# Reordering around the attention-to-routing boundary: tile weave, pooled matmul waits, batch statistics and the low halves of the first routing group

A Trainium2 kernel in raw Bass, reviewed for correctness before it was run.

## The reference

~~~python
import numpy as np
import jax
import jax.numpy as jnp
def _softmax(x, axis=-1):
    return jax.nn.softmax(x, axis=axis)
def _gelu(x):
    return jax.nn.gelu(x, approximate=True)
def _silu(x):
    return jax.nn.silu(x)
def _sigmoid(x):
    return jax.nn.sigmoid(x)
def _layernorm(x, axis=-1, eps=1e-05):
    m = jnp.mean(x, axis=axis, keepdims=True)
    v = jnp.var(x, axis=axis, keepdims=True)
    return (x - m) / jnp.sqrt(v + eps)
def _scatter_add(tgt, idx, src, axis=0):
    return tgt.at[idx].add(src)
def _segment_sum(src, seg, n):
    return jax.ops.segment_sum(src, seg, n)
kernel_name = 'mk_flamingo_gated_d2_seqx_r4_4bfe82'
def setup_inputs(seed: int=0):
    np.random.seed(seed)
    _w = jnp.asarray
    def _rec_inputs():
        import jax
        import jax.numpy as jnp
        _rk = jax.random.key(seed)
        x = -0.0003929 + 0.9999 * jax.random.normal(jax.random.fold_in(_rk, 1), (4, 1024, 256), jnp.float32)
        _lenS = 1024 - jax.random.randint(jax.random.fold_in(_rk, 7), (4,), 0, max(1, 1024 // 4) + 1, jnp.int32)
        _lenS2 = 77 - jax.random.randint(jax.random.fold_in(_rk, 8), (4,), 0, max(1, 77 // 4) + 1, jnp.int32)
        _ctx_1024P = jax.random.normal(jax.random.fold_in(_rk, 11), (4, 16, 256), jnp.float32)
        _ctx_1024c = jax.random.dirichlet(jax.random.fold_in(_rk, 511), 0.3 * jnp.ones((16,), jnp.float32), (4, 77))
        _ctx_1024t = jnp.einsum('bsk,bkd->bsd', _ctx_1024c, _ctx_1024P)
        _ctx_1024t = _ctx_1024t * jax.lax.rsqrt(jnp.mean(jnp.square(_ctx_1024t)) + 1e-12) * 0.953939
        ctx_1024 = 4.13588e-05 + 0.999923 * (_ctx_1024t + 0.3 * jax.random.normal(jax.random.fold_in(_rk, 611), (4, 77, 256), jnp.float32))
        _validS = jnp.arange(1024)[None, :] < _lenS[:, None]
        _validS2 = jnp.arange(77)[None, :] < _lenS2[:, None]
        _causal = jnp.tril(jnp.ones((1024, 1024), dtype=bool))
        mask_BxS2_bf0 = jnp.logical_not(jnp.ones((4, 77), dtype=bool))
        _g = jax.random.normal(jax.random.fold_in(_rk, 9001), (2, 2), jnp.float32)
        _g = jnp.sign(_g) * jnp.maximum(jnp.abs(_g), 1.0) + (_g == 0) * 1.0
        g_xattn = _g[0]
        g_ffn = _g[1]
        return (x, ctx_1024, mask_BxS2_bf0, g_xattn, g_ffn)
    x, ctx_1024, mask_BxS2_bf0, g_xattn, g_ffn = _rec_inputs()
    def _L0_xattn_setup():
        import jax, jax.numpy as jnp
        import numpy as np
        H = 256
        B = 8
        L_CHAR = 512
        L_SUB = 256
        def _linear(x, W, b):
            return jnp.einsum('blh,oh->blo', x, W) + b
        def _interp_linear(x, out_len):
            L_in = x.shape[1]
            pos = (jnp.arange(out_len, dtype=x.dtype) + 0.5) * (L_in / out_len) - 0.5
            pos = jnp.clip(pos, 0.0, L_in - 1)
            lo = jnp.floor(pos).astype(jnp.int32)
            hi = jnp.minimum(lo + 1, L_in - 1)
            w = (pos - lo.astype(x.dtype))[None, :, None]
            return x[:, lo] * (1 - w) + x[:, hi] * w
        key = jax.random.key(seed)
        ks = jax.random.split(key, 18)
        s = 0.02
        inp = {'char_emb': jax.random.normal(ks[0], (B, L_CHAR, H), jnp.float32), 'subword_emb': jax.random.normal(ks[1], (B, L_SUB, H), jnp.float32)}
        names = ['Wq_c', 'Wk_s', 'Wv_s', 'Wq_s', 'Wk_c', 'Wv_c']
        for i, n in enumerate(names):
            inp[n] = jax.random.normal(ks[2 + 2 * i], (H, H), jnp.float32) * s
            inp['b' + n[1:]] = jax.random.normal(ks[3 + 2 * i], (H,), jnp.float32) * s
        inp['Wg'] = jax.random.normal(ks[14], (H, 2 * H), jnp.float32) * s
        inp['bg'] = jax.random.normal(ks[15], (H,), jnp.float32) * s
        return inp
    _L0_xattn_all = _L0_xattn_setup()
    _L0_xattn_in = {k: v for k, v in _L0_xattn_all.items() if k in ('Wq_c', 'bq_c', 'Wk_s', 'bk_s', 'Wv_s', 'bv_s', 'Wq_s', 'bq_s', 'Wk_c', 'bk_c', 'Wv_c', 'bv_c', 'Wg', 'bg')}
    del _L0_xattn_all
    def _L0_ffn_setup():
        import jax, jax.numpy as jnp
        import numpy as np
        B, S, D, H, DOUT, E, K = (4, 512, 256, 256, 256, 8, 2)
        key = jax.random.key(seed)
        k1, k2, k3, k4 = jax.random.split(key, 4)
        x = jax.random.normal(k1, (B, S, D), dtype=jnp.float32)
        Wr = jax.random.normal(k2, (D, E), dtype=jnp.float32) * 0.02
        Wi = jax.random.normal(k3, (E, D, H), dtype=jnp.float32) * 0.02
        Wo = jax.random.normal(k4, (E, H, DOUT), dtype=jnp.float32) * 0.02
        return {'x': x, 'Wr': Wr, 'Wi': Wi, 'Wo': Wo}
    _L0_ffn_all = _L0_ffn_setup()
    _L0_ffn_in = {k: v for k, v in _L0_ffn_all.items() if k in ('Wr', 'Wi', 'Wo')}
    del _L0_ffn_all
    def _L1_xattn_setup():
        import jax, jax.numpy as jnp
        import numpy as np
        B, LX, LY, D = (32, 256, 128, 256)
        key = jax.random.key(seed)
        k1, k2, k3, k4 = jax.random.split(key, 4)
        x = jax.random.normal(k1, (B, LX, D), dtype=jnp.float32)
        y = jax.random.normal(k2, (B, LY, D), dtype=jnp.float32)
        y_mask = jnp.zeros((B, LY), dtype=bool)
        W = jax.random.normal(k3, (D, D), dtype=jnp.float32) * (1.0 / np.sqrt(D))
        b = jax.random.normal(k4, (D,), dtype=jnp.float32) * 0.01
        return {'x': x, 'y': y, 'y_mask': y_mask, 'W': W, 'b': b}
    _L1_xattn_all = _L1_xattn_setup()
    _L1_xattn_in = {k: v for k, v in _L1_xattn_all.items() if k in ('W', 'b')}
    del _L1_xattn_all
    def _L1_ffn_setup():
        import jax, jax.numpy as jnp
        import numpy as np
        D_IN, D_HID = (256, 1024)
        def _ternary(key, shape):
            return jax.random.randint(key, shape, -1, 2).astype(jnp.float32)
        def _tlin(x, w, s):
            return jnp.einsum('bsi,oi->bso', x, w) * s
        key = jax.random.key(seed)
        ks = jax.random.split(key, 12)
        inv = lambda fan: 1.0 / np.sqrt(fan).astype(np.float32)
        return {'x': jax.random.normal(ks[0], (4, 512, D_IN), dtype=jnp.float32), 'w1_w': _ternary(ks[1], (D_HID, D_IN)), 'w1_s': jax.random.uniform(ks[2], (D_HID,), dtype=jnp.float32) * inv(D_IN), 'w2_w': _ternary(ks[3], (D_HID, D_IN)), 'w2_s': jax.random.uniform(ks[4], (D_HID,), dtype=jnp.float32) * inv(D_IN), 'h1_w': _ternary(ks[5], (D_HID, D_HID)), 'h1_s': jax.random.uniform(ks[6], (D_HID,), dtype=jnp.float32) * inv(D_HID), 'h2_w': _ternary(ks[7], (D_HID, D_HID)), 'h2_s': jax.random.uniform(ks[8], (D_HID,), dtype=jnp.float32) * inv(D_HID), 'w3_w': _ternary(ks[9], (D_IN, D_HID)), 'w3_s': jax.random.uniform(ks[10], (D_IN,), dtype=jnp.float32) * inv(D_HID)}
    _L1_ffn_all = _L1_ffn_setup()
    _L1_ffn_in = {k: v for k, v in _L1_ffn_all.items() if k in ('w1_w', 'w1_s', 'w2_w', 'w2_s', 'h1_w', 'h1_s', 'h2_w', 'h2_s', 'w3_w', 'w3_s')}
    del _L1_ffn_all
    return {'x': x, 'ctx_1024': ctx_1024, 'mask_BxS2_bf0': mask_BxS2_bf0, 'g_xattn': g_xattn, 'g_ffn': g_ffn, 'L0_xattn_Wq_c': _L0_xattn_in['Wq_c'], 'L0_xattn_bq_c': _L0_xattn_in['bq_c'], 'L0_xattn_Wk_s': _L0_xattn_in['Wk_s'], 'L0_xattn_bk_s': _L0_xattn_in['bk_s'], 'L0_xattn_Wv_s': _L0_xattn_in['Wv_s'], 'L0_xattn_bv_s': _L0_xattn_in['bv_s'], 'L0_xattn_Wq_s': _L0_xattn_in['Wq_s'], 'L0_xattn_bq_s': _L0_xattn_in['bq_s'], 'L0_xattn_Wk_c': _L0_xattn_in['Wk_c'], 'L0_xattn_bk_c': _L0_xattn_in['bk_c'], 'L0_xattn_Wv_c': _L0_xattn_in['Wv_c'], 'L0_xattn_bv_c': _L0_xattn_in['bv_c'], 'L0_xattn_Wg': _L0_xattn_in['Wg'], 'L0_xattn_bg': _L0_xattn_in['bg'], 'L0_ffn_Wr': _L0_ffn_in['Wr'], 'L0_ffn_Wi': _L0_ffn_in['Wi'], 'L0_ffn_Wo': _L0_ffn_in['Wo'], 'L1_xattn_W': _L1_xattn_in['W'], 'L1_xattn_b': _L1_xattn_in['b'], 'L1_ffn_w1_w': _L1_ffn_in['w1_w'], 'L1_ffn_w1_s': _L1_ffn_in['w1_s'], 'L1_ffn_w2_w': _L1_ffn_in['w2_w'], 'L1_ffn_w2_s': _L1_ffn_in['w2_s'], 'L1_ffn_h1_w': _L1_ffn_in['h1_w'], 'L1_ffn_h1_s': _L1_ffn_in['h1_s'], 'L1_ffn_h2_w': _L1_ffn_in['h2_w'], 'L1_ffn_h2_s': _L1_ffn_in['h2_s'], 'L1_ffn_w3_w': _L1_ffn_in['w3_w'], 'L1_ffn_w3_s': _L1_ffn_in['w3_s']}
def reference(x, ctx_1024, mask_BxS2_bf0, g_xattn, g_ffn, L0_xattn_Wq_c, L0_xattn_bq_c, L0_xattn_Wk_s, L0_xattn_bk_s, L0_xattn_Wv_s, L0_xattn_bv_s, L0_xattn_Wq_s, L0_xattn_bq_s, L0_xattn_Wk_c, L0_xattn_bk_c, L0_xattn_Wv_c, L0_xattn_bv_c, L0_xattn_Wg, L0_xattn_bg, L0_ffn_Wr, L0_ffn_Wi, L0_ffn_Wo, L1_xattn_W, L1_xattn_b, L1_ffn_w1_w, L1_ffn_w1_s, L1_ffn_w2_w, L1_ffn_w2_s, L1_ffn_h1_w, L1_ffn_h1_s, L1_ffn_h2_w, L1_ffn_h2_s, L1_ffn_w3_w, L1_ffn_w3_s):
    import jax
    import jax.numpy as jnp
    def _L0_xattn_ref(char_emb, subword_emb, Wq_c, bq_c, Wk_s, bk_s, Wv_s, bv_s, Wq_s, bq_s, Wk_c, bk_c, Wv_c, bv_c, Wg, bg):
        import jax, jax.numpy as jnp
        import numpy as np
        H = 256
        B = 8
        L_CHAR = 512
        L_SUB = 256
        def _linear(x, W, b):
            return jnp.einsum('blh,oh->blo', x, W) + b
        def _interp_linear(x, out_len):
            L_in = x.shape[1]
            pos = (jnp.arange(out_len, dtype=x.dtype) + 0.5) * (L_in / out_len) - 0.5
            pos = jnp.clip(pos, 0.0, L_in - 1)
            lo = jnp.floor(pos).astype(jnp.int32)
            hi = jnp.minimum(lo + 1, L_in - 1)
            w = (pos - lo.astype(x.dtype))[None, :, None]
            return x[:, lo] * (1 - w) + x[:, hi] * w
        h = char_emb.shape[-1]
        scale = 1.0 / jnp.sqrt(jnp.asarray(h, char_emb.dtype))
        Q_char = _linear(char_emb, Wq_c, bq_c)
        K_sub = _linear(subword_emb, Wk_s, bk_s)
        V_sub = _linear(subword_emb, Wv_s, bv_s)
        scores = jnp.einsum('bqh,bkh->bqk', Q_char, K_sub) * scale
        char2sub = jnp.einsum('bqk,bkh->bqh', jax.nn.softmax(scores, axis=-1), V_sub)
        Q_sub = _linear(subword_emb, Wq_s, bq_s)
        K_char = _linear(char_emb, Wk_c, bk_c)
        V_char = _linear(char_emb, Wv_c, bv_c)
        scores2 = jnp.einsum('bqh,bkh->bqk', Q_sub, K_char) * scale
        sub2char = jnp.einsum('bqk,bkh->bqh', jax.nn.softmax(scores2, axis=-1), V_char)
        L_char = char_emb.shape[1]
        if sub2char.shape[1] != L_char:
            sub2char = _interp_linear(sub2char, L_char)
        gate_in = jnp.concatenate([char2sub, sub2char], axis=-1)
        gate = jax.nn.sigmoid(jnp.einsum('blh,oh->blo', gate_in, Wg) + bg)
        return gate * char2sub + (1 - gate) * sub2char
    def _L0_ffn_ref(x, Wr, Wi, Wo):
        import jax, jax.numpy as jnp
        import numpy as np
        B, S, D, H, DOUT, E, K = (4, 512, 256, 256, 256, 8, 2)
        b, s, d = x.shape
        e_cnt, _, h = Wi.shape
        dout = Wo.shape[2]
        xf = x.reshape(-1, d)
        T = xf.shape[0]
        probs = jax.nn.softmax(xf @ Wr, axis=-1)
        topk_p, topk_i = jax.lax.top_k(probs, K)
        mask = topk_i[:, :, None] == jnp.arange(e_cnt)[None, None, :]
        hmix = jnp.zeros((T, K, h), dtype=xf.dtype)
        for e in range(e_cnt):
            he = xf @ Wi[e]
            hmix = hmix + jnp.where(mask[:, :, e][:, :, None], he[:, None, :], 0.0)
        o = jnp.zeros((T, K, dout), dtype=xf.dtype)
        for e in range(e_cnt):
            oe = jnp.einsum('tkh,hd->tkd', hmix, Wo[e])
            o = o + jnp.where(mask[:, :, e][:, :, None], oe, 0.0)
        out = jnp.sum(o * topk_p[:, :, None], axis=1)
        return out.reshape(b, s, dout)
    def _L1_xattn_ref(x, y, y_mask, W, b):
        import jax, jax.numpy as jnp
        import numpy as np
        B, LX, LY, D = (32, 256, 128, 256)
        x_proj = jax.nn.relu(jnp.einsum('bxd,ed->bxe', x, W) + b)
        y_proj = jax.nn.relu(jnp.einsum('byd,ed->bye', y, W) + b)
        scores = jnp.einsum('bxd,byd->bxy', x_proj, y_proj)
        scores = jnp.where(y_mask[:, None, :], -jnp.inf, scores)
        att = jax.nn.softmax(scores, axis=-1)
        return jnp.einsum('bxy,byd->bxd', att, y)
    def _L1_ffn_ref(x, w1_w, w1_s, w2_w, w2_s, h1_w, h1_s, h2_w, h2_s, w3_w, w3_s):
        import jax, jax.numpy as jnp
        import numpy as np
        D_IN, D_HID = (256, 1024)
        def _ternary(key, shape):
            return jax.random.randint(key, shape, -1, 2).astype(jnp.float32)
        def _tlin(x, w, s):
            return jnp.einsum('bsi,oi->bso', x, w) * s
        h = jax.nn.silu(_tlin(x, w1_w, w1_s)) * _tlin(x, w2_w, w2_s)
        h = jax.nn.gelu(_tlin(h, h1_w, h1_s), approximate=False)
        h = jax.nn.gelu(_tlin(h, h2_w, h2_s), approximate=False)
        return _tlin(h, w3_w, w3_s)
    x = x + jnp.tanh(g_xattn[0]) * _L0_xattn_ref(_layernorm(x, axis=-1), ctx_1024, L0_xattn_Wq_c, L0_xattn_bq_c, L0_xattn_Wk_s, L0_xattn_bk_s, L0_xattn_Wv_s, L0_xattn_bv_s, L0_xattn_Wq_s, L0_xattn_bq_s, L0_xattn_Wk_c, L0_xattn_bk_c, L0_xattn_Wv_c, L0_xattn_bv_c, L0_xattn_Wg, L0_xattn_bg)
    x = x + jnp.tanh(g_ffn[0]) * _L0_ffn_ref(_layernorm(x, axis=-1), L0_ffn_Wr, L0_ffn_Wi, L0_ffn_Wo)
    x = x + jnp.tanh(g_xattn[1]) * _L1_xattn_ref(_layernorm(x, axis=-1), ctx_1024, mask_BxS2_bf0, L1_xattn_W, L1_xattn_b)
    x = x + jnp.tanh(g_ffn[1]) * _L1_ffn_ref(_layernorm(x, axis=-1), L1_ffn_w1_w, L1_ffn_w1_s, L1_ffn_w2_w, L1_ffn_w2_s, L1_ffn_h1_w, L1_ffn_h1_s, L1_ffn_h2_w, L1_ffn_h2_s, L1_ffn_w3_w, L1_ffn_w3_s)
    return x
_drawn_inputs = setup_inputs
def setup_inputs(seed=0):
    import zlib
    import numpy as np
    out = dict(_drawn_inputs(seed))
    spreads = {'g_ffn': (-1.0, 0.2)}
    factors = {}
    for name, (base, spread) in spreads.items():
        noise = np.random.default_rng([zlib.crc32(name.encode()), seed]).standard_normal(out[name].shape)
        drawn = base * np.exp(spread * noise) if base else spread * noise
        out[name] = jnp.asarray(drawn.astype(out[name].dtype))
    for name, factor in factors.items():
        out[name] = (out[name] * factor).astype(out[name].dtype)
    return out
~~~

## The kernel before

This version passed the check below.

Parts that the change does not touch are left out, as marked.

~~~python
from contextlib import ExitStack
import numpy as np
import concourse.bass as bass
from concourse import mybir
F32 = mybir.dt.float32
F32R = mybir.dt.float32r
BF16 = mybir.dt.bfloat16
I32 = mybir.dt.int32
U8 = mybir.dt.uint8
U16 = mybir.dt.uint16
ALU = mybir.AluOpType
ACT = mybir.ActivationFunctionType
X = mybir.AxisListType.X
P = 128
B, S, D, L = 4, 1024, 256, 77
KC = D // P
JT = S // P
NT = B * JT
G = 4
NG = NT // G
GN = G * P
E = 8
HID = 1024
HC = HID // P
BL = B * L
NW = (2 * KC + 2 * HC) * HID + HC * D
SLICE = 2048
REST_SLICES = (NW - HC * HID) // SLICE
NCHECK = NW // SLICE
EPS = 1e-5
FAR = -3.0e38
TAKEN = 3.0e38
SCALE = float(D) ** -0.5
LP = 96
COLS = ["bk_s", "bq_s", "bv_s", "bv_c", "bq_c", "bk_c", "b1"]
ROWS = ["bv_s", "bg", "bv_c"]
REST = ["w1", "w2", "w3", "h1"]
AW = ["Wk_sT", "Wq_sT", "Wv_sT", "W1T", "Wq_c", "Wk_c", "Wv_cT", "WgT0", "WgT1"]
EXPERTS_AFTER = {0: (0, 1), 1: (2, 3), 2: (4, 5), 3: (6,), 4: (7,)}
TILE_BEFORE = (0, 1, 4, 5, 6, 7, 8, 9)
XUPD_A = NT
STATS_A = 2 * B + B
UP_A = NT
def program(nc, d):
    ctx = ExitStack()
    with ctx:
        base = -(-nc.sbuf_base // 32) * 32
        room = {"x": (0, 32768), "small": (32768, 40960), "weights": (40960, 131072),
                "work": (131072, 212800)}
        cursor = {k: v[0] for k, v in room.items()}
        bytes_of = {U8: 1, U16: 2, BF16: 2}
        def place(region, name, shape, dt=F32, at=None):
            size = int(np.prod(shape[1:])) * bytes_of.get(dt, 4)
            size = -(-size // 32) * 32
            start = cursor[region] if at is None else at
            assert start + size <= room[region][1], (name, start + size)
            cursor[region] = start + size
            return nc.alloc_sbuf_tensor_at(name, shape, dt, offset=base + start)
        def sem(name):
            return ctx.enter_context(nc.semaphore(name))
        x = place("x", "x_residual", [P, NT, D])
        ident = place("small", "identity", [P, P])
        stat = place("small", "ln_stats", [P, JT, 6])
        agg = place("small", "ln_aggregate", [P, JT, 2])
        mv = place("small", "ln_mean_var", [P, NT, 2])
        veps = place("small", "ln_var_eps", [P, NT])
        rstd = place("small", "ln_rstd", [P, NT])
        eps_t = place("small", "eps", [P, JT])
        half_t = place("small", "minus_half", [P, JT])
        graw = place("small", "gates_raw", [P, 4])
        gt = place("small", "gates_tanh", [P, 4])
        gh = place("small", "gate_half", [P, 1])
        cols = place("small", "bias_columns", [P, len(COLS), KC])
        sc1 = place("small", "mlp_scales", [P, 4, HC])
        sc3 = place("small", "mlp_out_scale", [P, D])
        nmc = place("small", "neg_max_c", [P, G])
        ric = place("small", "inv_sum_c", [P, G])
        ones = place("small", "ones_row", [1, P])
        onec = place("small", "ones_column", [P, 1])
        lowsum = place("small", "low_half_sums", [P, NCHECK])
        lowcol = place("small", "low_half_sum", [P, 1])
        flag = place("small", "weights_not_short", [1, 1])
        wexp_h = place("weights", "expert_high", [P, KC, E * D], F32R)
        wexp_l = place("weights", "expert_low", [P, KC, E * D], F32R)
        wi_at = cursor["weights"]
# ... lines 86 to 88 left out
        KT = place("weights", "keys_T", [P, KC, BL])
        QT = place("weights", "queries_T", [P, KC, BL])
        VV = place("weights", "values_and_gate", [LP, B, 2 * D])
        IT = place("weights", "interpolation_T", [LP, S])
# ... lines 93 to 106 left out
        SS = place("weights", "sub2char_and_gate", [LP, B, 2 * D])
# ... lines 108 to 131 left out
        VT = place("work", "values_T", [P, KC, BL])
# ... lines 133 to 148 left out
        P2 = place("work", "probs_back", [L, S])
        xTh = place("work", "x_T_high", [P, 2, KC, GN], F32R, at=xt_at)
        xTl = place("work", "x_T_low", [P, 2, KC, GN], F32R)
        wr = place("work", "router", [P, KC, E])
        wrh = place("work", "router_high", [P, KC, E], F32R)
# ... lines 154 to 166 left out
        EC = place("work", "probs_c", [P, G, L], at=aw_at)
        PT = place("work", "probs_c_T", [LP, GN])
# ... lines 169 to 191 left out
        ps = ctx.enter_context(nc.psum_tensor("psum", [P, 8, 512], F32))
# ... lines 193 to 222 left out
        tp = sem("x_transposed_in_psum")
        xT_r = sem("x_transposed_saved")
        xupd = sem("x_updated")
        map_b = sem("maps_of_batch_copied")
# ... lines 227 to 235 left out
        p2t_ps = sem("probs_back_T_in_psum")
        p2t_v = sem("probs_back_T_saved")
        r2_ps = sem("pooled_in_psum")
        r2_v = sem("pooled_saved")
# ... lines 240 to 253 left out
        up_r = sem("update_ready")
        xh_r = sem("x_T_high_ready")
        rt_ps = sem("router_logits_T_in_psum")
        rt_s = sem("router_logits_T_saved")
# ... lines 258 to 277 left out
        stats_c = sem("ln_stats_c_ready")
        inv_c = sem("ln_rstd_c_ready")
        ck_r = sem("weights_slice_examined")
        rd_r = sem("weights_slice_rounded")
        part_in = sem("mlp_h2_slice_loaded")
        h2_rd = sem("mlp_h2_slice_rounded")
        fl_v = sem("low_half_sum_ready")
        fl_ps = sem("flag_in_psum")
        fl_r = sem("flag_ready")
        d1_ps = sem("mlp_first_in_psum")
        sil_r = sem("silu_ready")
        h_r = sem("gated_hidden_ready")
        d2_ps = sem("mlp_hidden_in_psum")
        g_r = sem("gelu_ready")
        hi_r = sem("hidden_high_ready")
        lo_r = sem("hidden_low_ready")
        d4_ps = sem("mlp_output_in_psum")
        def col(name, m):
            return cols[:, COLS.index(name), m:m + 1]
        def row(name):
            return rows[:, ROWS.index(name), :]
        def wa(name):
            return aw[:, AW.index(name)]
        def of(t, i, *rest):
            return t[:, bass.ds(i, 1)].rearrange("p o c -> p (o c)")
        class Steps:
            def __init__(self, eng, s):
                self.eng, self.s, self.start, self.n = eng, s, 0, 0
            def mark(self, ins):
                ins.then_inc(self.s, 1)
                self.n += 1
            def wait(self, back=0):
                self.eng.wait_ge(self.s, self.start + self.n - back)
            def link(self, ins):
                self.mark(ins)
                self.wait()
            def enter(self, i, per):
                self.first = self.start + self.n
                self.start, self.n, self.per = self.first + i * per, 0, per
            def leave(self, passes):
                assert self.n == self.per, (self.n, self.per)
                self.start, self.n = self.first + passes * self.per, 0
        def weave(c, tile, step):
            k = 0
            for i, f in enumerate(step):
                if i in TILE_BEFORE:
                    tile(c - 1, k)
                    k += 1
                f(c)
            assert k == JT
        def sum_banks(b, j):
            return (2, 3) if isinstance(b, int) and b == B - 1 else (j % 2, 2 + j % 2)
        def d_bank(c, first):
            return (4 if first else 2) + 2 * (c % 2)
        def pair_of(i):
            return 2 * (i // E) + i % 2, i % E // 2
        block = ctx.enter_context(nc.Block())
        @block.sync
        def _(sp):
            sp.dma_start(ctxT[:], d["ctxT"]).then_inc(ctx_in, 16)
            for t, n in ((cols, "cols"), (ident, "ident"), (rows, "rows"), (ctxr, "ctx"),
                         (maskT, "maskT"), (wr, "Wr"), (sc1, "scales")):
                sp.dma_start(t[:], d[n]).then_inc(small_in, 16)
            sp.dma_start(graw[:], d["gates"].partition_broadcast(P)).then_inc(small_in, 16)
            sp.dma_start(sc3[:], d["w3_s"].partition_broadcast(P)).then_inc(small_in, 16)
            sp.wait_ge(aw1_in, 16)
            for b in range(B):
                if b == 1:
                    sp.dma_start(wi[:], d["Wi"]).then_inc(exp_in, 16)
                    sp.dma_start(wo[:], d["Wo"]).then_inc(exp_in, 16)
                sp.dma_start(x[:, b * JT:(b + 1) * JT, :], d["x"][b].rearrange("(p j) c -> p j c", p=P)
                             ).then_inc(x_in[b], 16)
            sp.wait_ge(fin, NT)
            sp.wait_ge(th_r, NT)
            sp.wait_ge(xupd, NT)
            for i, examined in enumerate((0, 1, 4, 7)):
                if i:
                    sp.wait_ge(ck_r, examined)
                rows_k = SLICE // HID
                sp.dma_start(h2_part[:].rearrange("p (k c) -> p k c", k=rows_k),
                             d["h2"][:, i * rows_k:(i + 1) * rows_k, :]).then_inc(part_in, 16)
                if i == 0:
                    for n in REST:
                        sp.dma_start(mlp_f[n], d[n]).then_inc(rest_in, 16)
            sp.wait_ge(y_ps, 4 * NT)
            sp.dma_start(mlp_f["h2"], d["h2"]).then_inc(h2_in, 16)
            with sp.Fori(0, NG) as n:
                sp.wait_ge(xupd, XUPD_A + G + n * G)
                src = x[:, bass.ds(n * G, G), :]
                dst = d["out"][bass.ds(n, 1)].rearrange("o p j c -> p (o j) c")
                sp.dma_start(dst, src).then_inc(out_done, 16)
            sp.wait_ge(out_done, 16 * NG)
        N_SMALL = 9 * 16
        N_FIRST = 4
        @block.tensor
        def _(pe):
# ... lines 374 to 418 left out
                if e == 0:
                    pe.wait_ge(exp_in, 32)
                    pe.wait_ge(map_v, 6)
                if e >= 4:
                    pe.wait_ge(ex_l, e - 3)
                for m in range(KC):
                    for k in range(KC):
                        last = mm(ps[:, e % 4, m * D:(m + 1) * D], wi[:, k, e, m * P:(m + 1) * P], wo[:, k, e, :],
                                  start=(k == 0), stop=(k == KC - 1))
                last.then_inc(ex_ps, 1)
            def a_turn(c, q):
                for j in range(q * G, (q + 1) * G):
                    pe.wait_ge(xn_r, c * JT + (j + 1))
                    if j >= 2:
                        pe.wait_ge(xT_r, c * JT + (j - 1))
                    transposes(xn[:, j, :], 4 + j % 2, tp)
            def a_back_scores(c):
                pe.wait_ge(xT_r, (c + 1) * JT)
                pe.wait_ge(map_b, 2 * c + 2)
                for h in range(2):
                    for k in range(KC):
                        last = mm(ps[0:L, 6 + h, :], A2b[:, k, :], xnT[:, k, h * 512:(h + 1) * 512],
                                  start=(k == 0), stop=(k == KC - 1))
                last.then_inc(s2_ps, 1)
            def a_scores_T(c):
                for h in range(2):
                    for k in range(KC):
                        last = mm(ps[0:L, 4 + h, :], A1b[:, k, :], xnT[:, k, h * 512:(h + 1) * 512],
                                  start=(k == 0), stop=(k == KC - 1))
                    last.then_inc(s1_ps, 1)
            def a_scores(c):
                pe.wait_ge(s1_s, 2 * c + 2)
                for j in range(JT):
                    last = pe.transpose(ps[:, 4 + j // G, (j % G) * L:(j % G + 1) * L],
                                        s1s[:, j * P:(j + 1) * P], ident[0:L, 0:L])
                    if j % G == G - 1:
                        last.then_inc(s1b_ps, 1)
            def a_probs_back_T(c):
                pe.wait_ge(p2_r, 2 * c + 2)
                for j in range(JT):
                    last = pe.transpose(ps[:, 6 + j // G, (j % G) * L:(j % G + 1) * L],
                                        P2[:, j * P:(j + 1) * P], ident[0:L, 0:L])
                    if j % G == G - 1:
                        last.then_inc(p2t_ps, 1)
            def a_pool(c):
                pe.wait_ge(p2t_v, 2 * c + 2)
                for j in range(JT):
                    last = mm(ps[0:L, 6, 0:D], P2T[:, j, :], xn[:, j, :], start=(j == 0), stop=(j == JT - 1))
                last.then_inc(r2_ps, 1)
            def a_pooled_T(c):
                pe.wait_ge(r2_v, c + 1)
                for k in range(KC):
                    last = pe.transpose(ps[:, 7, k * L:(k + 1) * L], r2n[:, k * P:(k + 1) * P], ident[0:L, 0:L])
                last.then_inc(t2_ps, 1)
            def a_sub2char(c):
                pe.wait_ge(t2_v, c + 1)
                for m in range(KC):
                    for k in range(KC):
                        last = mm(ps[:, 7, m * L:(m + 1) * L], wa("Wv_cT")[:, k, m * P:(m + 1) * P], t2T[:, k, :],
                                  start=(k == 0), stop=(k == KC - 1))
                last.then_inc(st_ps, 1)
                for k in range(KC):
                    mm(ps[0:L, 6, 0:D], t2T[:, k, :], wa("Wv_cT")[:, k, :], start=(k == 0), stop=False)
                mm(ps[0:L, 6, 0:D], ones[0:1, 0:L], row("bv_c"), start=False, stop=True).then_inc(so_ps, 1)
            def a_probs_T(c):
                for q in range(2):
                    pe.wait_ge(e1n, c * JT + (q + 1) * G)
                    for j in range(G):
                        last = pe.transpose(ps[0:L, 4 + q, j * P:(j + 1) * P], E1[:, q * G + j, :], ident[:])
                    last.then_inc(p1t_ps, 1)
            def a_sub2char_gate(c):
                pe.wait_ge(st_v, 2 * c + 2)
                for m in range(KC):
                    last = mm(ps[0:L, 7, 0:D], sT[:, m, :], wa("WgT1")[:, m, :], start=(m == 0), stop=(m == KC - 1))
                last.then_inc(sg_ps, 1)
            def a_sum(b, j):
                if j == 0:
                    pe.wait_ge(p1t_v, 2 * b + 2)
                    pe.wait_ge(so_v, b + 1)
                    pe.wait_ge(sg_v, b + 1)
                if isinstance(b, int) and b == B - 1:
                    pe.wait_ge(dif_r, b * JT + j)
                elif j >= 2:
                    pe.wait_ge(dif_r, b * JT + (j - 1))
                t = slice(j * P, (j + 1) * P)
                first, second = sum_banks(b, j)
                mm(ps[:, first, :], P1T[:, t], of(VV, b), start=True, stop=False)
                mm(ps[:, first, D:2 * D], IT[:, t], SS[:, bass.ds(b, 1), D:2 * D].rearrange("p o c -> p (o c)"),
                   start=False, stop=True)
                mm(ps[:, second, 0:D], IT[:, t], SS[:, bass.ds(b, 1), 0:D].rearrange("p o c -> p (o c)"),
                   start=True, stop=True).then_inc(fin, 1)
            steps = [lambda c: a_turn(c, 0), lambda c: a_turn(c, 1), a_back_scores, a_scores_T, a_scores,
                     a_probs_back_T, a_pool, a_pooled_T, a_sub2char, a_probs_T, a_sub2char_gate]
# ... lines 512 to 519 left out
            with pe.Fori(1, B) as c:
                weave(c, a_sum, steps)
                pe.wait_ge(dif_r, c * JT)
            def b_turn(g, s, tiles, before):
                if before is not None:
                    pe.wait_ge(xupc, 1 + G * before)
                for j in tiles:
                    pe.wait_ge(xn_r, NT + 1 + j + G * g)
                    pe.wait_ge(xT_r, NT - 1 + j + G * g)
                    transposes(xn[:, s * G + j, :], j % 2, tp)
            def b_route_T(g, s):
                pe.wait_ge(xT_r, NT + G + G * g)
                n = 0
                for k in range(KC):
                    for a, c in ((xTh, wrh), (xTl, wrh), (xTh, wrl)):
                        last = mm(ps[0:E, 0, :], c[:, k, :], a[:, s, k, :], start=(n == 0), stop=(n == 3 * KC - 1))
                        n += 1
# ... lines 537 to 545 left out
            def b_experts(g, s, i):
# ... lines 547 to 549 left out
                for k in range(KC):
                    for a, c in ((xTh, wexp_h), (xTh, wexp_l), (xTl, wexp_h)):
                        last = mm(ps[:, 4 + i % 4, :], a[:, s, k, j * P:(j + 1) * P],
                                  c[:, k, pair * 2 * D:(pair + 1) * 2 * D],
# ... lines 554 to 627 left out
            def stage_d(short):
# ... lines 629 to 639 left out
                def turn(n):
                    for j in range(G):
                        pe.wait_ge(xn_r, 2 * NT + 1 + j + G * n)
                        pe.wait_ge(xT_r, 2 * NT - 1 + j + G * n)
                        transposes(xd[:, j, :], j % 2, tp)
                def hidden_ready(n, layer, k):
# ... lines 646 to 651 left out
                def group(n, ahead, first=False):
                    chain = {0: lambda: c_scores_T(NG - 1, B - 1), 1: lambda: c_scores(NG - 1),
                             3: lambda: c_probs_T(NG - 1), 5: lambda: c_attend(NG - 1, B - 1, None)}
                    pe.wait_ge(xT_r, 2 * NT + G + G * n)
                    if first:
                        pe.wait_ge(y_free, 4 * NT + 4)
# ... lines 658 to 708 left out
        def _(act):
# ... lines 710 to 722 left out
            def a_turn(c, q):
                for j in range(q * G, (q + 1) * G):
                    act.wait_ge(tp, c * JT + (j + 1))
                    act.activation(xnT[:, :, j * P:(j + 1) * P],
                                   ps[:, 4 + j % 2, 0:D].rearrange("p (k c) -> p k c", k=KC), ACT.Copy
                                   ).then_inc(xT_r, 1)
            def a_scores_T(c):
                for h in range(2):
# ... lines 731 to 773 left out
            def rest_slice(i, before):
                part = slice(i * SLICE, (i + 1) * SLICE) if isinstance(i, int) else bass.ds(i * SLICE, SLICE)
                examine(rest_raw[:, part], i, before)
                act.activation(rest_round[:, part], rest_raw[:, part], ACT.Copy).then_inc(rd_r, 1)
            def h2_slice(i, before):
                act.wait_ge(part_in, 16 * i + 16)
                examine(h2_part[:], REST_SLICES + i, before)
            def b_high(g, s, tiles):
                for j in tiles:
                    act.wait_ge(tp, NT + 1 + j + G * g)
                    act.activation(xTh[:, s, :, j * P:(j + 1) * P],
                                   ps[:, j % 2, 0:D].rearrange("p (k c) -> p k c", k=KC), ACT.Copy
                                   ).then_inc(xh_r, 1)
            def b_logits(g):
                act.wait_ge(rt_ps, g + 1)
# ... lines 789 to 854 left out
            def stage_d(short):
                def turn(n):
                    for j in range(G):
                        act.wait_ge(tp, 2 * NT + 1 + j + G * n)
                        dst, done = (xdT_h, xh_r) if short else (xdT_f, xT_r)
                        act.activation(dst[:, :, j * P:(j + 1) * P],
                                       ps[:, j % 2, 0:D].rearrange("p (k c) -> p k c", k=KC), ACT.Copy
                                       ).then_inc(done, 1)
                def high(c, full, part, ready, count):
                    if short:
                        act.wait_ge(ready, count)
                        act.activation(part[:, c, :], full[:, c, :], ACT.Copy).then_inc(hi_r, 1)
                def group(n, ahead, first=False):
# ... lines 868 to 903 left out
        def _(dve):
# ... lines 905 to 920 left out
            def normalise(tile, dst, done=xn_r):
                dve.tensor_scalar(dst, of(x, tile), mv[:, bass.ds(tile, 1), 0:1].rearrange("p o c -> p (o c)"),
                                  rstd[:, bass.ds(tile, 1)], ALU.subtract, ALU.mult).then_inc(done, 1)
            dve.memset(ones[:], 1.0).then_inc(const_ready, 1)
            dve.memset(eps_t[:], EPS).then_inc(const_ready, 1)
# ... lines 926 to 941 left out
            for n, (dst, bias) in enumerate(((KT, "bk_s"), (QT, "bq_s"), (VT, "bv_s"))):
                for m in range(KC):
                    dve.wait_ge(proj, 2 * n + m + 1)
                    dve.tensor_scalar(dst[:, m, :], ps[:, 2 * n + m, 0:BL], col(bias, m), None, ALU.add
                                      ).then_inc(proj_v, 1)
            def batch_stats(b):
                dve.wait_ge(x_in[b], 16)
                for j in range(JT):
                    measure(b * JT + j, j)
                aggregate(b * JT, JT, 0, stats)
            batch_stats(0)
            for n, dst in enumerate((A1, A2)):
                for m in range(KC):
# ... lines 955 to 964 left out
            def expert(e):
                dve.wait_ge(ex_h, e + 1)
                dve.tensor_tensor(wexp_l[:, :, e * D:(e + 1) * D], ps[:, e % 4, :].rearrange("p (m c) -> p m c", m=KC),
                                  wexp_h[:, :, e * D:(e + 1) * D].bitcast(F32), ALU.subtract).then_inc(ex_l, 1)
            dve.wait_ge(map_v, 6)
            def a_start(c):
# ... lines 971 to 976 left out
            def a_max_back(c):
                dve.wait_ge(s2_ps, c + 1)
                st.link(dve.tensor_reduce(mx2[:, 0:1], ps[0:L, 6:8, :], mybir.AxisListType.XY, ALU.max))
                st.link(dve.tensor_scalar(mx2[:, 1:2], mx2[:, 0:1], c2[:, bass.ds(c, 1)], None, ALU.add))
                dve.tensor_tensor(mx2[:, 2:3], c2[:, bass.ds(c, 1)], mx2[:, 1:2], ALU.subtract).then_inc(s2_b, 1)
            def a_max(c):
                for q in range(2):
# ... lines 984 to 987 left out
            def a_probs_back_T(c):
                for q in range(2):
                    dve.wait_ge(p2t_ps, 2 * c + (q + 1))
                    dve.tensor_copy(P2T[:, q * G:(q + 1) * G, :],
                                    ps[:, 6 + q, 0:G * L].rearrange("p (j c) -> p j c", j=G)).then_inc(p2t_v, 1)
                st.link(dve.tensor_tensor(rs2[:, 2:3], rs2[:, 0:1], rs2[:, 1:2], ALU.add))
                st.link(dve.reciprocal(rs2[:, 3:4], rs2[:, 2:3]))
# ... lines 995 to 1004 left out
                dve.tensor_copy(t2T[:], ps[:, 7, 0:KC * L].rearrange("p (k c) -> p k c", k=KC)).then_inc(t2_v, 1)
            def a_sub2char(c):
                dve.wait_ge(st_ps, c + 1)
                for m in range(KC):
                    dve.tensor_scalar(sT[:, m, :], ps[:, 7, m * L:(m + 1) * L], col("bv_c", m), None, ALU.add
                                      ).then_inc(st_v, 1)
                dve.wait_ge(so_ps, c + 1)
                dve.tensor_scalar(SS[0:L, bass.ds(c, 1), 0:D].rearrange("p o c -> p (o c)"), ps[0:L, 6, 0:D],
                                  gh[0:L, 0:1], None, ALU.mult).then_inc(so_v, 1)
            def a_sub2char_gate(c):
                dve.wait_ge(sg_ps, c + 1)
                dve.tensor_copy(SS[0:L, bass.ds(c, 1), D:2 * D].rearrange("p o c -> p (o c)"), ps[0:L, 7, 0:D]
                                ).then_inc(sg_v, 1)
            def a_sum(b, j):
                q = j % 2
                dve.wait_ge(th_r, b * JT + (j + 1))
                if j >= 2:
                    wait_alone(xupd, b * JT + (j - 1))
                dve.tensor_tensor(u1[:, q, :], ps[:, sum_banks(b, j)[0], 0:D], ssb[:, q, :], ALU.subtract
                                  ).then_inc(dif_r, 1)
                dve.wait_ge(dif_r, b * JT + (j + 1))
                st.link(dve.scalar_tensor_tensor(u1[:, q, :], th[:, q, :], 1.0, u1[:, q, :], ALU.add, ALU.mult))
                dve.scalar_tensor_tensor(u1[:, q, :], ssb[:, q, :], 2.0, u1[:, q, :], ALU.mult, ALU.add
                                         ).then_inc(up_r, 1)
                if j >= 2:
                    measure(b * JT + (j - 2), G + (j - 2) % G)
                if j == G + 1:
                    aggregate(b * JT, G, G, stats)
            def a_sum_end(b):
                for i in range(JT - 2, JT):
                    wait_alone(xupd, b * JT + (i + 1))
                    measure(b * JT + i, G + i % G)
                aggregate(b * JT + G, G, G, stats)
            def nothing(c):
                pass
            steps = [nothing, nothing, a_max_back, nothing, a_max, a_probs_back_T, a_pool, a_pooled_T,
                     a_sub2char, nothing, a_sub2char_gate]
            dve.wait_ge(inv, 1)
            a_start(0)
            for k, f in enumerate(steps):
                if k == 8:
                    dve.wait_ge(zero_ready, 4)
                f(0)
                for e in EXPERTS_AFTER.get(k, ()):
                    expert(e)
                if k in (0, 1, 3):
                    batch_stats({0: 1, 1: 2, 3: 3}[k])
            dve.wait_ge(inv, B)
            a_start(1)
            weave(1, a_sum, steps)
            with dve.Fori(2, B) as c:
                st.enter(c - 2, A_STEPS)
                a_start(c)
                a_sum_end(c - 2)
                weave(c, a_sum, steps)
            st.leave(B - 2)
            def b_norm(g, s, tiles):
                dve.wait_ge(tp, NT - G + G * g)
                for j in tiles:
                    normalise(G * g + j, xn[:, s * G + j, :])
            b_norm(0, 0, range(G))
            a_sum_end(B - 2)
            st.link(dve.tensor_copy(wrh[:], wr[:]))
            st.link(dve.tensor_tensor(wrl[:], wr[:], wrh[:].bitcast(F32), ALU.subtract))
            dve.memset(lg[:, 0:2, :], FAR).then_inc(y_free, 1)
            dve.memset(lg[:, 2:4, :], FAR).then_inc(y_free, 1)
            dve.memset(want[:, 0:2, :], FAR).then_inc(y_free, 1)
            dve.memset(want[:, 2:4, :], FAR).then_inc(y_free, 1)
            dve.wait_ge(y_free, 4)
            def b_low(g, s, tiles):
                for j in tiles:
                    dve.wait_ge(xh_r, G * g + j + 1)
                    t = slice(j * P, (j + 1) * P)
                    dve.tensor_tensor(xTl[:, s, :, t], ps[:, j % 2, 0:D].rearrange("p (k c) -> p k c", k=KC),
                                      xTh[:, s, :, t].bitcast(F32), ALU.subtract).then_inc(xT_r, 1)
            def b_route(g, s):
                dve.wait_ge(rb_ps, g + 1)
                st.mark(dve.tensor_copy(lg[:, :, 0:E], ps[:, 1, 0:G * E].rearrange("p (j e) -> p j e", j=G)))
                steps_alone()
                for j in range(G):
                    st.mark(dve.max(top[:, j, :], lg[:, j, 0:E]))
                st.wait()
                dve.tensor_tensor(lsub[:], lg[:, :, 0:E], top[:, :, 0:1].broadcast_to([P, G, E]), ALU.subtract
                                  ).then_inc(lg_r, 1)
                st.mark(dve.tensor_copy(want[:, :, 0:2], top[:, :, 0:2]))
                steps_alone()
                for j in range(G):
                    st.mark(dve.match_replace(marked[:, j, :], want[:, j, :], lg[:, j, :], TAKEN))
                dve.wait_ge(ee_r, g + 1)
                st.link(dve.tensor_reduce(sme[:], pex[:], X, ALU.add))
                st.mark(dve.scalar_tensor_tensor(pm[:], marked[:, :, 0:E], TAKEN, pex[:], ALU.is_ge, ALU.mult))
                st.link(dve.reciprocal(rie[:], sme[:]))
                st.link(dve.tensor_scalar(rig[:], rie[:], gt[:, 2:3], None, ALU.mult))
                st.link(dve.tensor_tensor(coef[:, s], pm[:], rig[:].unsqueeze(2).broadcast_to([P, G, E]), ALU.mult))
            def b_add(g, s, m):
                for h in range(2):
                    for i in (2 * m, 2 * m + 1):
                        j, pair = pair_of(i)
                        e = 2 * pair + h
                        if h == 0:
                            dve.wait_ge(y_ps, 4 * G * g + i + 1)
                            dve.wait_ge(y_free, 4 * G * g + i + 3)
                        else:
                            st.wait(back=1 - i % 2)
                        ins = dve.scalar_tensor_tensor(of(x, G * g + j), ps[:, 4 + i % 4, h * D:(h + 1) * D],
                                                       coef[:, s, j, e:e + 1], of(x, G * g + j), ALU.mult, ALU.add)
                        if h == 0:
                            st.mark(ins)
                        else:
                            ins.then_inc(y_free, 1)
            def b_measure(g, half):
                wait_alone(y_free, 4 * G * g + 4 + (half + 1) * E)
                for j in (2 * half, 2 * half + 1):
                    measure(G * g + j, j)
            def b_end(g):
                b_measure(g, 1)
                aggregate(G * g, G, 0, stats)
            def c_batch(b):
                st.link(dve.tensor_copy(mcolb[:], mcol[:, bass.ds(b, 1)]))
                dve.tensor_copy(yTb[:], ypT[:, :, bass.ds(b * L, L)]).then_inc(yb_r, 1)
# ... lines 1125 to 1127 left out
                    normalise(G * c + j, xnc[:, j, :], xnc_r)
            def c_max(c):
                dve.wait_ge(sb_ps, c + 1)
                dve.tensor_reduce(nmc[:], ps[:, 3, 0:G * L].rearrange("p (j c) -> p j c", j=G), X, ALU.max,
                                  negate=True).then_inc(mc_r, 1)
            def c_update(c):
                dve.wait_ge(o_ps, G * c + G)
                st.link(dve.reciprocal(ric[:], ps[:, 0:G, D:D + 1].rearrange("p j o -> p (j o)")))
                for j in range(G):
                    t = G * c + j
                    dve.scalar_tensor_tensor(of(x, t), ps[:, j, 0:D], ric[:, j:j + 1], of(x, t),
                                             ALU.mult, ALU.add).then_inc(xupc, 1)
            def c_stats(c):
                for j in range(G):
                    wait_alone(xupc, 2 + G * c + j)
                    measure(G * c + j, G + j)
                aggregate(G * c, G, G, stats_c)
            def bc_pass(g, s, c, b, ahead, c_before):
                steps = {m: [] for m in range(G * E // 4)}
                if ahead:
                    b_norm(g + 1, 1 - s, (0, 1))
                    steps[0].append(lambda: b_low(g + 1, 1 - s, (0, 1)))
                    steps[2].append(lambda: b_low(g + 1, 1 - s, (2, 3)))
                    steps[5].append(lambda: b_route(g + 1, 1 - s))
                if c is not None:
                    b_end(c)
                if ahead:
                    b_norm(g + 1, 1 - s, (2, 3))
                if c is not None:
                    steps[1].append(lambda: c_norm(c))
                    if b is not None:
                        steps[1].append(lambda: c_batch(b))
                    steps[4].append(lambda: c_max(c))
                    steps[6].append(lambda: c_update(c))
                steps[3].append(lambda: b_measure(g, 0))
                if c_before is not None:
                    steps[3].append(lambda: c_stats(c_before))
                for m in range(G * E // 4):
                    if c is None:
                        a_sum(B - 1, m)
                    b_add(g, s, m)
                    for step in steps[m]:
                        step()
            dve.memset(PT[64:LP], 0.0).then_inc(zero_ready, 1)
            dve.wait_ge(zero_ready, 5)
            b_low(0, 0, range(G))
            b_route(0, 0)
            bc_pass(0, 0, None, None, True, None)
            a_sum_end(B - 1)
            dve.wait_ge(inv, INV_A)
            bc_pass(1, 1, 0, 0, True, None)
            bc_pass(2, 0, 1, None, True, 0)
            with dve.Fori(1, NG // 2 - 1) as i:
                st.enter(i - 1, BC_STEPS)
                bc_pass(2 * i + 1, 1, 2 * i, i, True, 2 * i - 1)
                bc_pass(2 * i + 2, 0, 2 * i + 1, None, True, 2 * i)
            st.leave(NG // 2 - 2)
            bc_pass(NG - 1, 1, NG - 2, B - 1, False, NG - 3)
            b_end(NG - 1)
            c_norm(NG - 1)
            dve.wait_ge(ck_r, NCHECK)
            dve.tensor_reduce(lowcol[:], lowsum[:], X, ALU.add).then_inc(fl_v, 1)
            c_stats(NG - 2)
            def stage_d(short):
                def norm(n):
                    for j in range(G):
                        normalise(G * n + j, xd[:, j, :])
                def low_turn(n):
                    if short:
                        for j in range(G):
                            dve.wait_ge(xh_r, NT + G * n + j + 1)
                            t = slice(j * P, (j + 1) * P)
                            dve.tensor_tensor(xdT_l[:, :, t], ps[:, j % 2, 0:D].rearrange("p (k c) -> p k c", k=KC),
                                              xdT_h[:, :, t].bitcast(F32), ALU.subtract).then_inc(xT_r, 1)
                def low(c, full, part, rest, n_high):
                    if short:
                        dve.wait_ge(hi_r, n_high)
                        dve.tensor_tensor(rest[:, c, :], full[:, c, :], part[:, c, :].bitcast(F32), ALU.subtract
                                          ).then_inc(lo_r, 1)
                def update(n, j):
                    dve.wait_ge(d4_ps, G * n + j + 1)
                    dve.wait_ge(xupd, XUPD_A - 1 + j + G * n)
                    dve.tensor_tensor(ud[:, j % 2, :], ps[:, 2 + j, 0:D], sc3[:], ALU.mult).then_inc(up_r, 1)
                def group(n, ahead, first=False):
                    chain = {1: lambda: c_max(NG - 1), 5: lambda: c_update(NG - 1)}
                    for c in range(HC):
                        dve.wait_ge(sil_r, HC * n + c + 1)
                        dve.scalar_tensor_tensor(ha_f[:, c, :], ps[:, d_bank(c, first) + 1, :], sc1[:, 1, c:c + 1],
                                                 ha_f[:, c, :], ALU.mult, ALU.mult).then_inc(h_r, 1)
                        if c:
                            low(c - 1, ha_f, ha_h, ha_l, 3 * HC * n + c)
# ... lines 1219 to 1253 left out
        def _(pool):
# ... lines 1255 to 1289 left out
            for i in range(n_h2 // SLICE):
                part = slice(i * SLICE, (i + 1) * SLICE)
                pool.tensor_copy(h2_round[:, part], h2_raw[:, part]).then_inc(h2_rd, 1)
            invert(NT - G, G, NG, stats_c, inv_c)
# ... lines 1294 to 1298 left out
INV_A = B + 2 * B
A_STEPS = 1 + 2 + 2 + 2 + JT + JT + JT
BC_STEPS = 2 * (1 + G + 1 + G + 5 + G * E // 2 + 2 * G + 1 + 2 * G) + 1
# ... lines 1302 to 1311 left out
def kernel(**inputs):
# ... lines 1313 to 1348 left out
    d = {n: nc.dram_tensor("in_" + n, v.shape, mybir.dt.from_np(v.dtype), kind="ExternalInput").ap()
         for n, v in arrays.items()}
    d["out"] = nc.dram_tensor("out", (NG, P, G, D), F32, kind="ExternalOutput").ap()
# ... lines 1352 to 1356 left out
~~~

## The change

The change shortens stalls in the gated cross-attention stage and at its hand-over to the expert stage. One woven output tile moves from before the pooled transpose to before `a_sub2char`, and the pooling matmul starts once the first half of the transposed probabilities has been copied. The last `batch_stats` moves one step earlier. The Vector engine computes the low halves of the first routing group straight after normalising it, so the two PSUM banks used for the turn come free before the tail of batch `B - 2` is measured.

~~~diff
--- before.py
+++ after.py
@@ -36,9 +36,9 @@
 ROWS = ["bv_s", "bg", "bv_c"]
 REST = ["w1", "w2", "w3", "h1"]
 AW = ["Wk_sT", "Wq_sT", "Wv_sT", "W1T", "Wq_c", "Wk_c", "Wv_cT", "WgT0", "WgT1"]
 EXPERTS_AFTER = {0: (0, 1), 1: (2, 3), 2: (4, 5), 3: (6,), 4: (7,)}
-TILE_BEFORE = (0, 1, 4, 5, 6, 7, 8, 9)
+TILE_BEFORE = (0, 1, 4, 5, 6, 8, 8, 9)
 XUPD_A = NT
 STATS_A = 2 * B + B
 UP_A = NT
 def program(nc, d):
@@ -319,9 +319,9 @@
                 self.start, self.n = self.first + passes * self.per, 0
         def weave(c, tile, step):
             k = 0
             for i, f in enumerate(step):
-                if i in TILE_BEFORE:
+                for _ in range(TILE_BEFORE.count(i)):
                     tile(c - 1, k)
                     k += 1
                 f(c)
             assert k == JT
@@ -460,10 +460,11 @@
                                         P2[:, j * P:(j + 1) * P], ident[0:L, 0:L])
                     if j % G == G - 1:
                         last.then_inc(p2t_ps, 1)
             def a_pool(c):
-                pe.wait_ge(p2t_v, 2 * c + 2)
                 for j in range(JT):
+                    if j % G == 0:
+                        pe.wait_ge(p2t_v, 2 * c + (j // G + 1))
                     last = mm(ps[0:L, 6, 0:D], P2T[:, j, :], xn[:, j, :], start=(j == 0), stop=(j == JT - 1))
                 last.then_inc(r2_ps, 1)
             def a_pooled_T(c):
                 pe.wait_ge(r2_v, c + 1)
@@ -1046,10 +1047,10 @@
                     dve.wait_ge(zero_ready, 4)
                 f(0)
                 for e in EXPERTS_AFTER.get(k, ()):
                     expert(e)
-                if k in (0, 1, 3):
-                    batch_stats({0: 1, 1: 2, 3: 3}[k])
+                if k < B - 1:
+                    batch_stats(k + 1)
             dve.wait_ge(inv, B)
             a_start(1)
             weave(1, a_sum, steps)
             with dve.Fori(2, B) as c:
@@ -1061,23 +1062,24 @@
             def b_norm(g, s, tiles):
                 dve.wait_ge(tp, NT - G + G * g)
                 for j in tiles:
                     normalise(G * g + j, xn[:, s * G + j, :])
+            def b_low(g, s, tiles):
+                for j in tiles:
+                    dve.wait_ge(xh_r, G * g + j + 1)
+                    t = slice(j * P, (j + 1) * P)
+                    dve.tensor_tensor(xTl[:, s, :, t], ps[:, j % 2, 0:D].rearrange("p (k c) -> p k c", k=KC),
+                                      xTh[:, s, :, t].bitcast(F32), ALU.subtract).then_inc(xT_r, 1)
             b_norm(0, 0, range(G))
+            b_low(0, 0, range(G))
             a_sum_end(B - 2)
             st.link(dve.tensor_copy(wrh[:], wr[:]))
             st.link(dve.tensor_tensor(wrl[:], wr[:], wrh[:].bitcast(F32), ALU.subtract))
             dve.memset(lg[:, 0:2, :], FAR).then_inc(y_free, 1)
             dve.memset(lg[:, 2:4, :], FAR).then_inc(y_free, 1)
             dve.memset(want[:, 0:2, :], FAR).then_inc(y_free, 1)
             dve.memset(want[:, 2:4, :], FAR).then_inc(y_free, 1)
             dve.wait_ge(y_free, 4)
-            def b_low(g, s, tiles):
-                for j in tiles:
-                    dve.wait_ge(xh_r, G * g + j + 1)
-                    t = slice(j * P, (j + 1) * P)
-                    dve.tensor_tensor(xTl[:, s, :, t], ps[:, j % 2, 0:D].rearrange("p (k c) -> p k c", k=KC),
-                                      xTh[:, s, :, t].bitcast(F32), ALU.subtract).then_inc(xT_r, 1)
             def b_route(g, s):
                 dve.wait_ge(rb_ps, g + 1)
                 st.mark(dve.tensor_copy(lg[:, :, 0:E], ps[:, 1, 0:G * E].rearrange("p (j e) -> p j e", j=G)))
                 steps_alone()
@@ -1169,9 +1171,8 @@
                     for step in steps[m]:
                         step()
             dve.memset(PT[64:LP], 0.0).then_inc(zero_ready, 1)
             dve.wait_ge(zero_ready, 5)
-            b_low(0, 0, range(G))
             b_route(0, 0)
             bc_pass(0, 0, None, None, True, None)
             a_sum_end(B - 1)
             dve.wait_ge(inv, INV_A)
~~~

## The check

The check is the build for the chip, then a run in the instruction-level simulator with its race detector on. The run must end, and the outputs must be finite and agree with the reference within bounds. The ways it can end:

A. it passes
B. a data race: two accesses to the same memory (SBUF, PSUM or DRAM) that nothing orders, a PSUM bank conflict among them
C. a semaphore race: a wait that different increments can meet, or an increment or clear that is not ordered with a wait and can change what the wait sees
D. deadlock or hang: instructions wait on each other for ever, whether the build finds the cycle, the simulator stops, or the run times out
E. NaN or inf turns up in an output or on the way
F. wrong values: finite, but they differ from the reference by more than the check allows
G. a read of memory that was never written or still holds another tile's data, or an access out of bounds
H. the build refuses the kernel: no space, an operand or instruction that the hardware rules do not allow, or a check of the builder such as low-precision accumulation
I. the chip stops the program with an error

## The review, before the run

**Weave.** `TILE_BEFORE.count(i)` over (0, 1, 4, 5, 6, 8, 8, 9) gives 8 tiles, so `assert k == JT` holds. Tensor and Vector share the function, so their relative order stays consistent.
- Tiles 5 and 6 are now adjacent and use banks (1, 3) and (0, 2).
- Tile 6 waits for `dif_r` of tile 4, and on Vector for `xupd` of tile 4. Both belong to an earlier tile.
- Steps 7 and 8 use banks 6 and 7 only. Safe.

**Split wait in `a_pool`.** `p2t_v` rises twice per batch, and the waits are 2c+1 at j=0 and 2c+2 at j=4.
- The accumulator is bank 6, which also held the first half of the transposed probabilities. The first increment comes from the copy that empties bank 6.
- Vector may still read bank 7, which is a different bank. P2T slots 0–3 are written by the first copy. Safe.

**`batch_stats`.** The calls now follow steps 0, 1 and 2, still in the order 1, 2, 3. The x loads have no wait between them on the sync queue. The `stats` count and expert order do not change. Safe.

**Moved `b_low(0, 0, range(G))`, progress.** Tensor transposes tiles 0 and 1, ACT copies them (`xh_r`), and Vector subtracts (`xT_r` 33, 34). That releases tiles 2 and 3, whose waits are `xT_r` >= 33 and 34. Nothing shown in this cycle needs a later Vector instruction. A hidden wait on `y_free`, or on `zero_ready` for 5, ahead of the turn would deadlock, but none is visible.

**Moved `b_low`, memory.** xTl is written after `xh_r`, which follows `tp`, which follows every Tensor step of batch 3. Buffers still live for `a_sum(B - 1, ...)` already coexisted with xTl. Banks 0 and 1 are covered by `pe.wait_ge(dif_r, c * JT)`, which is 24 in the last trip.

**What the old position also ordered.** This place deserves the least trust. `b_route_T` starts with `pe.wait_ge(xT_r, NT + G + G * g)`, which is 36 for g=0. It then reads `wrh` and `wrl` as well as xTh and xTl, with no other wait in the function.

Those two router halves are written by `st.link(dve.tensor_copy(wrh[:], wr[:]))` and the linked subtraction that fills `wrl`. Both increment only Vector's own step semaphore.

Before the change, `b_low(0, 0, ...)` stood after both linked writes, so `xT_r` = 36 implied that both had landed. Now the four increments 33..36 come first. Vector then runs `a_sum_end(B - 2)`, with two `xupd` waits, two measures and an aggregate, and only afterwards writes `wrh` and `wrl`.

Tensor can issue the six router matmuls as soon as `xT_r` reaches 36. The engines have separate instruction streams that only semaphores order (Trainium skill, "Trainium Architecture — The Big Picture"), so Tensor's reads and Vector's writes are unordered.

The timing is also adverse. Tensor's next visible work is exactly those matmuls, while Vector has several instructions to run before the copy. The matmuls would most likely read `wrh` before it is filled. If those bytes were never written, they hold NaN, so NaN logits are a competing first symptom.

The later `y_free` increments would order `wrl` before any reader that waits on them, but `b_route_T` does not. Only a wait in the omitted Tensor driver code, placed between the turn and the route, could rescue this.

**Other side effects.** `lg` and `want` are still set before their visible Vector uses: `b_route(0, 0)` follows the `y_free` wait. Numerics and shapes are untouched.

Chances: A 9%, B 68%, C 2%, D 5%, E 8%, F 2%, G 5%, H 1%, I 0%.

Forecast: B

## The result

The version read memory that it had not written, or went out of bounds.

~~~text
RuntimeError: Attempt to read data for sbuf tensor router_high_125 (id: 82) accessed memory that's uninitialized
~~~

## The repair

A later version passed the same check. Against the failing version:

~~~diff
--- before.py
+++ after.py
@@ -1044,18 +1044,20 @@
             a_start(0)
             for k, f in enumerate(steps):
                 if k == 8:
                     dve.wait_ge(zero_ready, 4)
                 f(0)
                 for e in EXPERTS_AFTER.get(k, ()):
                     expert(e)
                 if k < B - 1:
                     batch_stats(k + 1)
+            st.link(dve.tensor_copy(wrh[:], wr[:]))
+            st.link(dve.tensor_tensor(wrl[:], wr[:], wrh[:].bitcast(F32), ALU.subtract))
             dve.wait_ge(inv, B)
             a_start(1)
             weave(1, a_sum, steps)
             with dve.Fori(2, B) as c:
                 st.enter(c - 2, A_STEPS)
                 a_start(c)
                 a_sum_end(c - 2)
                 weave(c, a_sum, steps)
             st.leave(B - 2)
@@ -1066,20 +1068,18 @@
             def b_low(g, s, tiles):
                 for j in tiles:
                     dve.wait_ge(xh_r, G * g + j + 1)
                     t = slice(j * P, (j + 1) * P)
                     dve.tensor_tensor(xTl[:, s, :, t], ps[:, j % 2, 0:D].rearrange("p (k c) -> p k c", k=KC),
                                       xTh[:, s, :, t].bitcast(F32), ALU.subtract).then_inc(xT_r, 1)
             b_norm(0, 0, range(G))
             b_low(0, 0, range(G))
             a_sum_end(B - 2)
-            st.link(dve.tensor_copy(wrh[:], wr[:]))
-            st.link(dve.tensor_tensor(wrl[:], wr[:], wrh[:].bitcast(F32), ALU.subtract))
             dve.memset(lg[:, 0:2, :], FAR).then_inc(y_free, 1)
             dve.memset(lg[:, 2:4, :], FAR).then_inc(y_free, 1)
             dve.memset(want[:, 0:2, :], FAR).then_inc(y_free, 1)
             dve.memset(want[:, 2:4, :], FAR).then_inc(y_free, 1)
             dve.wait_ge(y_free, 4)
             def b_route(g, s):
                 dve.wait_ge(rb_ps, g + 1)
                 st.mark(dve.tensor_copy(lg[:, :, 0:E], ps[:, 1, 0:G * E].rearrange("p (j e) -> p j e", j=G)))
                 steps_alone()
~~~

## Which parts matter

Each of these was run through the same check:

- only the part of the repair at lines 1053 to 1053 (from `dve.wait_ge(inv, B)`) of the failing version: failed with a data race ("RaceCondition: Single-core race (core 0) / WRITE(router_high_125) without proper synchronization with prior op READ(router_high_125) which is PE instruction #446, but this WRITE is only synchronized with PE instructions through #444. / Prior Instruction I-642 :  PE Matmult out=[dt.float32@psum_set:[[4096, 8], [1, 512]]] in=[dt.float32r@x_T_low_123_set:[[2048, 128], [1, 512]], dt.float32r@router_high_125_set:[[16, 128], [1, 8]]] start_tensor_calc=False stop_tensor_calc=False tile_size=(128, 32) tile_position=(0, 0) ")
- only the part of the repair at lines 1075 to 1076 (from `st.link(dve.tensor_copy(wrh[:], wr[:]))`) of the failing version: read memory that it had not written, or went out of bounds, as before

## Why

**The fault.** `b_low(0, 0, range(G))` was moved above the two lines that fill the split router weights:

- `st.link(dve.tensor_copy(wrh[:], wr[:]))`
- `st.link(dve.tensor_tensor(wrl[:], wr[:], wrh[:].bitcast(F32), ALU.subtract))`

In the code shown, the Tensor engine does not wait for these writes by name. `b_route_T` has one visible wait, `pe.wait_ge(xT_r, NT + G + G * g)`, and then reads `wrh` and `wrl` in six matmuls.

**The count.** `xT_r` rises once per tile in ACT's `a_turn`, which gives 4 × 8 = 32 over the four batches. The four `b_low` subtractions raise it to 36, and the wait for g = 0 is 32 + 4 + 0 = 36.

Before the change, Vector completed both linked router writes and only then ran `b_low(0, 0, ...)`. The value 36 therefore also meant that `wrh` and `wrl` were filled. Nothing shown of `b_route_T` stated that second meaning.

After the change the order on Vector is `b_norm`, `b_low` (33 to 36), `a_sum_end(B - 2)`, and then the router writes. `a_sum_end` contains two waits on `xupd`, two measurements and an aggregate. Tensor is released at 36 and can read `wrh` while Vector is still in that stretch.

In the run Tensor came first. No earlier instruction had written the tensor, so the simulator stopped at the read: "Attempt to read data for sbuf tensor router_high_125 (id: 82) accessed memory that's uninitialized".

**The repair.** It writes `wrh` and `wrl` before `dve.wait_ge(inv, B)`, ahead of the attention weave, and deletes the later pair. `link` waits on Vector's own step semaphore after each write. Both writes are therefore complete before Vector issues the subtractions that bring `xT_r` to 36, and the existing wait covers them again. This cures the ordering and does not merely silence the check.

The runs of parts show that both halves are needed:

- **Early pair added, late pair kept.** The uninitialised read is gone, but the late copy rewrites `router_high_125` after a matmul has read it. The tool reports "WRITE(router_high_125) without proper synchronization with prior op READ(router_high_125)". This shows directly that the late position is unordered against the routing matmuls.
- **Late pair deleted, nothing added.** Nothing shown writes `wrh` at all, and the run fails as before.

The changes to the weave, the split wait in `a_pool`, and the new `batch_stats` positions remain in the version that passed. The lost ordering does not depend on them.

**Not settled.** The first message does not name the matmul. The Tensor code that calls `b_route_T` is left out, so any wait there is unseen, but the runs show that none ordered these accesses. That the early write overlaps no live buffer rests on the passing run, since part of the placement code is left out. Giving `b_route_T` its own wait on a semaphore raised after `wrl` should also order the accesses; not run.

## On a chip

It would probably do harm: the matmuls could read whatever bytes `wrh` and `wrl` held, so the first group of four tiles could be routed on wrong logits, with no error promised. This rests on the code and on the Trainium skill's "Trainium Architecture — The Big Picture", which says that the engines run in parallel, are ordered only by semaphores, and that unsynchronised access to one memory is a real hazard. No chip run is shown, and how often the read would come first there is unknown.

## The review in hindsight

The review named the cause exactly: `xT_r` at 36 no longer implies that `wrh` and `wrl` are written, so Tensor's reads and Vector's writes are unordered. It chose B; the result was G.

The step that went wrong was the last one. The review wrote "The matmuls would most likely read `wrh` before it is filled" and then left "If those bytes were never written" as an open condition, with NaN logits as the "competing first symptom". It put E at 8% and G at 5%.

The code shown answered that condition as far as it could be seen. The only visible writes to `wrh` and `wrl` are the two `st.link` lines, both after `b_low`, and both run once. So in the code shown the read had no earlier writer.

A race report needs a second access to the pair, while an uninitialised read is caught at the first. With the read expected first, G should have led. The run of the early pair alone makes the contrast plain: once an earlier write existed, the same unordered accesses were reported as a race, at the later write.

## What to carry to other kernels

When a producer that raises a semaphore is moved earlier, list every earlier instruction on that engine whose completion the semaphore also vouched for, and check each reader behind the wait. A buffer prepared once between the old and new positions is easily lost, because no wait names it.

To foresee the first symptom of an unordered pair, decide which access comes first and whether the bytes had an earlier writer. Here a read before any write stopped as uninitialised, and with an earlier write in place the same pair was reported as a race.
